# State-space phase: semaphores that announce the low-order halves of the split normalised input

A Trainium2 kernel in raw Bass, reviewed for correctness before it was run.

## The reference

~~~python
import numpy as np
import jax
import jax.numpy as jnp
def _softmax(x, axis=-1):
    return jax.nn.softmax(x, axis=axis)
def _gelu(x):
    return jax.nn.gelu(x, approximate=True)
def _silu(x):
    return jax.nn.silu(x)
def _sigmoid(x):
    return jax.nn.sigmoid(x)
def _layernorm(x, axis=-1, eps=1e-05):
    m = jnp.mean(x, axis=axis, keepdims=True)
    v = jnp.var(x, axis=axis, keepdims=True)
    return (x - m) / jnp.sqrt(v + eps)
def _scatter_add(tgt, idx, src, axis=0):
    return tgt.at[idx].add(src)
def _segment_sum(src, seg, n):
    return jax.ops.segment_sum(src, seg, n)
kernel_name = 'mk_perceiver_d1_seqx_r4_f0b60f'
def setup_inputs(seed: int=0):
    np.random.seed(seed)
    _w = jnp.asarray
    def _rec_inputs():
        import jax
        import jax.numpy as jnp
        _rk = jax.random.key(seed)
        x = 7.22e-05 + 1 * jax.random.normal(jax.random.fold_in(_rk, 1), (64, 32, 256), jnp.float32)
        _lenS = 32 - jax.random.randint(jax.random.fold_in(_rk, 7), (64,), 0, max(1, 32 // 4) + 1, jnp.int32)
        _lenS2 = 257 - jax.random.randint(jax.random.fold_in(_rk, 8), (64,), 0, max(1, 257 // 4) + 1, jnp.int32)
        _ctx_768P = jax.random.normal(jax.random.fold_in(_rk, 11), (64, 16, 192), jnp.float32)
        _ctx_768c = jax.random.dirichlet(jax.random.fold_in(_rk, 511), 0.3 * jnp.ones((16,), jnp.float32), (64, 257))
        _ctx_768t = jnp.einsum('bsk,bkd->bsd', _ctx_768c, _ctx_768P)
        _ctx_768t = _ctx_768t * jax.lax.rsqrt(jnp.mean(jnp.square(_ctx_768t)) + 1e-12) * 0.953939
        ctx_768 = -0.000191848 + 0.999787 * (_ctx_768t + 0.3 * jax.random.normal(jax.random.fold_in(_rk, 611), (64, 257, 192), jnp.float32))
        return (x, ctx_768)
    x, ctx_768 = _rec_inputs()
    def _L0_xattn_setup():
        import jax, jax.numpy as jnp
        import numpy as np
        NUM_HEADS = 16
        CLAMP = 10000.0
        key = jax.random.key(seed)
        ks = jax.random.split(key, 8)
        B, Nq, Nkv, Cq, Ckv = (4, 512, 512, 256, 192)
        s_q = 1.0 / np.sqrt(Cq)
        s_kv = 1.0 / np.sqrt(Ckv)
        return {'query': jax.random.normal(ks[0], (B, Nq, Cq), jnp.float32), 'key_value': jax.random.normal(ks[1], (B, Nkv, Ckv), jnp.float32), 'Wq': jax.random.normal(ks[2], (Cq, Cq), jnp.float32) * s_q, 'bq': jnp.zeros((Cq,), jnp.float32), 'Wk': jax.random.normal(ks[3], (Ckv, Cq), jnp.float32) * s_kv, 'bk': jnp.zeros((Cq,), jnp.float32), 'Wv': jax.random.normal(ks[4], (Ckv, Cq), jnp.float32) * s_kv, 'bv': jnp.zeros((Cq,), jnp.float32), 'Wo': jax.random.normal(ks[5], (Cq, Cq), jnp.float32) * s_q, 'bo': jnp.zeros((Cq,), jnp.float32)}
    _L0_xattn_all = _L0_xattn_setup()
    _L0_xattn_in = {k: v for k, v in _L0_xattn_all.items() if k in ('Wq', 'bq', 'Wk', 'bk', 'Wv', 'bv', 'Wo', 'bo')}
    del _L0_xattn_all
    def _L0_attn_setup():
        import jax, jax.numpy as jnp
        import numpy as np
        B, L, D, H, E, F, STEPS, TOPK = (2, 256, 256, 16, 8, 512, 3, 2)
        HD = D // H
        def layernorm(x, g, b, eps=1e-05):
            m = jnp.mean(x, -1, keepdims=True)
            v = jnp.var(x, -1, keepdims=True)
            return (x - m) * jax.lax.rsqrt(v + eps) * g + b
        def gated_attention(x, Wqkv, Wout, Wgate):
            b, l, d = x.shape
            qkv = (x @ Wqkv).reshape(b, l, 3, H, HD)
            q, k, v = [jnp.moveaxis(qkv[:, :, i], 1, 2) for i in range(3)]
            attn = jax.nn.softmax(jnp.einsum('bhqd,bhkd->bhqk', q, k) * HD ** (-0.5), axis=-1)
            out = jnp.einsum('bhqk,bhkd->bhqd', attn, v)
            out = jnp.moveaxis(out, 1, 2).reshape(b, l, d)
            return out @ Wout * jax.nn.sigmoid(x @ Wgate)
        def ssm(x, Win, cw, cb, Wout):
            xz = x @ Win
            xs, z = jnp.split(xz, 2, axis=-1)
            xt = jnp.swapaxes(xs, 1, 2)
            y = jax.lax.conv_general_dilated(xt, cw, window_strides=(1,), padding=[(3, 0)], dimension_numbers=('NCH', 'OIH', 'NCH'), feature_group_count=D) + cb[None, :, None]
            xc = jax.nn.silu(jnp.swapaxes(y, 1, 2))
            return xc * jax.nn.sigmoid(z) @ Wout
        def moe(x, Wg, W1, W2, W3):
            b, l, d = x.shape
            flat = x.reshape(-1, d)
            probs = jax.nn.softmax(flat @ Wg, axis=-1)
            topp, topi = jax.lax.top_k(probs, TOPK)
            topp = topp / (jnp.sum(topp, -1, keepdims=True) + 1e-08)
            T = flat.shape[0]
            cw = jnp.zeros((T, E), flat.dtype).at[jnp.arange(T)[:, None], topi].add(topp)
            out = jnp.zeros_like(flat)
            for e in range(E):
                h = jax.nn.silu(flat @ W1[e]) * (flat @ W3[e])
                out = out + cw[:, e:e + 1] * (h @ W2[e])
            return out.reshape(b, l, d)
        key = jax.random.key(seed)
        ks = jax.random.split(key, 16)
        def n(k, shape, scale=0.02):
            return jax.random.normal(k, shape, jnp.float32) * scale
        return dict(x=jax.random.normal(ks[0], (B, L, D), jnp.float32), Wr=n(ks[1], (D, 2)), br=jnp.zeros((2,), jnp.float32), step_bias=jnp.zeros((STEPS,), jnp.float32), ln1_g=jnp.ones((D,), jnp.float32), ln1_b=jnp.zeros((D,), jnp.float32), ln2_g=jnp.ones((D,), jnp.float32), ln2_b=jnp.zeros((D,), jnp.float32), ls1=jnp.full((D,), 1e-05, jnp.float32), ls2=jnp.full((D,), 1e-05, jnp.float32), Wqkv=n(ks[2], (D, 3 * D)), Wout=n(ks[3], (D, D)), Wgate=n(ks[4], (D, D)), Win_ssm=n(ks[5], (D, 2 * D)), conv_w=n(ks[6], (D, 1, 4)), conv_b=jnp.zeros((D,), jnp.float32), Wout_ssm=n(ks[7], (D, D)), Wg=n(ks[8], (D, E)), W1=n(ks[9], (E, D, F)), W2=n(ks[10], (E, F, D)), W3=n(ks[11], (E, D, F)))
    _L0_attn_all = _L0_attn_setup()
    _L0_attn_in = {k: v for k, v in _L0_attn_all.items() if k in ('Wr', 'br', 'step_bias', 'ln1_g', 'ln1_b', 'ln2_g', 'ln2_b', 'ls1', 'ls2', 'Wqkv', 'Wout', 'Wgate', 'Win_ssm', 'conv_w', 'conv_b', 'Wout_ssm', 'Wg', 'W1', 'W2', 'W3')}
    del _L0_attn_all
    def _L0_ffn_setup():
        import jax, jax.numpy as jnp
        import numpy as np
        E = 8
        K = 2
        CAP_FACTOR = 1.0
        key = jax.random.key(seed)
        ks = jax.random.split(key, 5)
        B, T, C, H = (4, 512, 256, 1024)
        x = jax.random.normal(ks[0], (B, T, C), dtype=jnp.float32)
        Wr = jax.random.normal(ks[1], (C, E), dtype=jnp.float32) * 0.02
        br = jnp.zeros((E,), jnp.float32)
        W1 = jax.random.normal(ks[2], (E, C, H), dtype=jnp.float32) * 0.02
        b1 = jnp.zeros((E, H), jnp.float32)
        W2 = jax.random.normal(ks[3], (E, H, C), dtype=jnp.float32) * 0.02
        b2 = jnp.zeros((E, C), jnp.float32)
        return {'x': x, 'Wr': Wr, 'br': br, 'W1': W1, 'b1': b1, 'W2': W2, 'b2': b2}
    _L0_ffn_all = _L0_ffn_setup()
    _L0_ffn_in = {k: v for k, v in _L0_ffn_all.items() if k in ('Wr', 'br', 'W1', 'b1', 'W2', 'b2')}
    del _L0_ffn_all
    return {'x': x, 'ctx_768': ctx_768, 'L0_xattn_Wq': _L0_xattn_in['Wq'], 'L0_xattn_bq': _L0_xattn_in['bq'], 'L0_xattn_Wk': _L0_xattn_in['Wk'], 'L0_xattn_bk': _L0_xattn_in['bk'], 'L0_xattn_Wv': _L0_xattn_in['Wv'], 'L0_xattn_bv': _L0_xattn_in['bv'], 'L0_xattn_Wo': _L0_xattn_in['Wo'], 'L0_xattn_bo': _L0_xattn_in['bo'], 'L0_attn_Wr': _L0_attn_in['Wr'], 'L0_attn_br': _L0_attn_in['br'], 'L0_attn_step_bias': _L0_attn_in['step_bias'], 'L0_attn_ln1_g': _L0_attn_in['ln1_g'], 'L0_attn_ln1_b': _L0_attn_in['ln1_b'], 'L0_attn_ln2_g': _L0_attn_in['ln2_g'], 'L0_attn_ln2_b': _L0_attn_in['ln2_b'], 'L0_attn_ls1': _L0_attn_in['ls1'], 'L0_attn_ls2': _L0_attn_in['ls2'], 'L0_attn_Wqkv': _L0_attn_in['Wqkv'], 'L0_attn_Wout': _L0_attn_in['Wout'], 'L0_attn_Wgate': _L0_attn_in['Wgate'], 'L0_attn_Win_ssm': _L0_attn_in['Win_ssm'], 'L0_attn_conv_w': _L0_attn_in['conv_w'], 'L0_attn_conv_b': _L0_attn_in['conv_b'], 'L0_attn_Wout_ssm': _L0_attn_in['Wout_ssm'], 'L0_attn_Wg': _L0_attn_in['Wg'], 'L0_attn_W1': _L0_attn_in['W1'], 'L0_attn_W2': _L0_attn_in['W2'], 'L0_attn_W3': _L0_attn_in['W3'], 'L0_ffn_Wr': _L0_ffn_in['Wr'], 'L0_ffn_br': _L0_ffn_in['br'], 'L0_ffn_W1': _L0_ffn_in['W1'], 'L0_ffn_b1': _L0_ffn_in['b1'], 'L0_ffn_W2': _L0_ffn_in['W2'], 'L0_ffn_b2': _L0_ffn_in['b2']}
def reference(x, ctx_768, L0_xattn_Wq, L0_xattn_bq, L0_xattn_Wk, L0_xattn_bk, L0_xattn_Wv, L0_xattn_bv, L0_xattn_Wo, L0_xattn_bo, L0_attn_Wr, L0_attn_br, L0_attn_step_bias, L0_attn_ln1_g, L0_attn_ln1_b, L0_attn_ln2_g, L0_attn_ln2_b, L0_attn_ls1, L0_attn_ls2, L0_attn_Wqkv, L0_attn_Wout, L0_attn_Wgate, L0_attn_Win_ssm, L0_attn_conv_w, L0_attn_conv_b, L0_attn_Wout_ssm, L0_attn_Wg, L0_attn_W1, L0_attn_W2, L0_attn_W3, L0_ffn_Wr, L0_ffn_br, L0_ffn_W1, L0_ffn_b1, L0_ffn_W2, L0_ffn_b2):
    import jax
    import jax.numpy as jnp
    def _L0_xattn_ref(query, key_value, Wq, bq, Wk, bk, Wv, bv, Wo, bo):
        import jax, jax.numpy as jnp
        import numpy as np
        NUM_HEADS = 16
        CLAMP = 10000.0
        B, Nq, Cq = query.shape
        Nkv = key_value.shape[1]
        H = NUM_HEADS
        D = Cq // H
        scale = D ** (-0.5)
        q = (query @ Wq + bq).reshape(B, Nq, H, D).transpose(0, 2, 1, 3)
        k = (key_value @ Wk + bk).reshape(B, Nkv, H, D).transpose(0, 2, 1, 3)
        v = (key_value @ Wv + bv).reshape(B, Nkv, H, D).transpose(0, 2, 1, 3)
        attn = jnp.einsum('bhqd,bhkd->bhqk', q, k) * scale
        attn = jnp.clip(attn, -CLAMP, CLAMP)
        attn = jax.nn.softmax(attn, axis=-1)
        attn = jnp.where(jnp.any(jnp.isnan(attn)), jnp.asarray(1.0 / Nkv, attn.dtype), attn)
        x = jnp.einsum('bhqk,bhkd->bqhd', attn, v).reshape(B, Nq, Cq)
        return x @ Wo + bo
    def _L0_attn_ref(x, Wr, br, step_bias, ln1_g, ln1_b, ln2_g, ln2_b, ls1, ls2, Wqkv, Wout, Wgate, Win_ssm, conv_w, conv_b, Wout_ssm, Wg, W1, W2, W3):
        import jax, jax.numpy as jnp
        import numpy as np
        B, L, D, H, E, F, STEPS, TOPK = (2, 256, 256, 16, 8, 512, 3, 2)
        HD = D // H
        def layernorm(x, g, b, eps=1e-05):
            m = jnp.mean(x, -1, keepdims=True)
            v = jnp.var(x, -1, keepdims=True)
            return (x - m) * jax.lax.rsqrt(v + eps) * g + b
        def gated_attention(x, Wqkv, Wout, Wgate):
            b, l, d = x.shape
            qkv = (x @ Wqkv).reshape(b, l, 3, H, HD)
            q, k, v = [jnp.moveaxis(qkv[:, :, i], 1, 2) for i in range(3)]
            attn = jax.nn.softmax(jnp.einsum('bhqd,bhkd->bhqk', q, k) * HD ** (-0.5), axis=-1)
            out = jnp.einsum('bhqk,bhkd->bhqd', attn, v)
            out = jnp.moveaxis(out, 1, 2).reshape(b, l, d)
            return out @ Wout * jax.nn.sigmoid(x @ Wgate)
        def ssm(x, Win, cw, cb, Wout):
            xz = x @ Win
            xs, z = jnp.split(xz, 2, axis=-1)
            xt = jnp.swapaxes(xs, 1, 2)
            y = jax.lax.conv_general_dilated(xt, cw, window_strides=(1,), padding=[(3, 0)], dimension_numbers=('NCH', 'OIH', 'NCH'), feature_group_count=D) + cb[None, :, None]
            xc = jax.nn.silu(jnp.swapaxes(y, 1, 2))
            return xc * jax.nn.sigmoid(z) @ Wout
        def moe(x, Wg, W1, W2, W3):
            b, l, d = x.shape
            flat = x.reshape(-1, d)
            probs = jax.nn.softmax(flat @ Wg, axis=-1)
            topp, topi = jax.lax.top_k(probs, TOPK)
            topp = topp / (jnp.sum(topp, -1, keepdims=True) + 1e-08)
            T = flat.shape[0]
            cw = jnp.zeros((T, E), flat.dtype).at[jnp.arange(T)[:, None], topi].add(topp)
            out = jnp.zeros_like(flat)
            for e in range(E):
                h = jax.nn.silu(flat @ W1[e]) * (flat @ W3[e])
                out = out + cw[:, e:e + 1] * (h @ W2[e])
            return out.reshape(b, l, d)
        accumulated = jnp.zeros_like(x)
        remainder = jnp.ones(x.shape[:2] + (1,), x.dtype)
        for step in range(STEPS):
            normed = layernorm(x, ln1_g, ln1_b)
            r = normed @ Wr + br
            alpha = jax.nn.sigmoid(r[..., 0:1])
            halt = jax.nn.sigmoid(r[..., 1:2] + step_bias[step])
            ssm_out = ssm(normed, Win_ssm, conv_w, conv_b, Wout_ssm)
            attn_out = gated_attention(normed, Wqkv, Wout, Wgate)
            blended = ls1 * ((1 - alpha) * ssm_out + alpha * attn_out)
            moe_out = moe(layernorm(x + blended, ln2_g, ln2_b), Wg, W1, W2, W3)
            step_output = x + blended + ls2 * moe_out
            weight = remainder if step == STEPS - 1 else halt * remainder
            accumulated = accumulated + weight * step_output
            remainder = jnp.clip(remainder - weight, 0.0, None)
        return accumulated + x
    def _L0_ffn_ref(x, Wr, br, W1, b1, W2, b2):
        import jax, jax.numpy as jnp
        import numpy as np
        E = 8
        K = 2
        CAP_FACTOR = 1.0
        B, T, C = x.shape
        N = B * T
        xf = x.reshape(N, C)
        logits = xf @ Wr + br
        topv, topi = jax.lax.top_k(logits, K)
        gates = jax.nn.softmax(topv, axis=-1)
        rw = jnp.zeros((N, E), xf.dtype).at[jnp.arange(N)[:, None], topi].set(gates)
        cap = int(N * K / E * CAP_FACTOR)
        sel = jax.nn.one_hot(topi, E, dtype=jnp.int32).sum(1)
        rank = jnp.cumsum(sel, axis=0) - sel
        keep = (sel > 0) & (rank < cap)
        tok = jnp.broadcast_to(jnp.arange(N, dtype=jnp.int32)[:, None], (N, E))
        eid = jnp.broadcast_to(jnp.arange(E, dtype=jnp.int32)[None, :], (N, E))
        rank_c = jnp.where(keep, rank, cap)
        buf = jnp.full((E, cap), N, dtype=jnp.int32)
        buf = buf.at[eid, rank_c].set(tok, mode='drop')
        xpad = jnp.concatenate([xf, jnp.zeros((1, C), xf.dtype)], axis=0)
        xg = xpad[buf]
        h = jax.nn.gelu(jnp.einsum('ecd,edh->ech', xg, W1) + b1[:, None, :], approximate=False)
        out = jnp.einsum('ech,ehd->ecd', h, W2) + b2[:, None, :]
        rw_pad = jnp.concatenate([rw, jnp.zeros((1, E), rw.dtype)], axis=0)
        w = rw_pad[buf, jnp.arange(E, dtype=jnp.int32)[:, None]]
        weighted = out * w[..., None]
        final = jnp.zeros((N + 1, C), xf.dtype).at[buf.reshape(-1)].add(weighted.reshape(-1, C))
        return final[:N].reshape(B, T, C)
    x = x + _L0_xattn_ref(_layernorm(x, axis=-1), ctx_768, L0_xattn_Wq, L0_xattn_bq, L0_xattn_Wk, L0_xattn_bk, L0_xattn_Wv, L0_xattn_bv, L0_xattn_Wo, L0_xattn_bo)
    x = x + _L0_attn_ref(_layernorm(x, axis=-1), L0_attn_Wr, L0_attn_br, L0_attn_step_bias, L0_attn_ln1_g, L0_attn_ln1_b, L0_attn_ln2_g, L0_attn_ln2_b, L0_attn_ls1, L0_attn_ls2, L0_attn_Wqkv, L0_attn_Wout, L0_attn_Wgate, L0_attn_Win_ssm, L0_attn_conv_w, L0_attn_conv_b, L0_attn_Wout_ssm, L0_attn_Wg, L0_attn_W1, L0_attn_W2, L0_attn_W3)
    x = x + _L0_ffn_ref(_layernorm(x, axis=-1), L0_ffn_Wr, L0_ffn_br, L0_ffn_W1, L0_ffn_b1, L0_ffn_W2, L0_ffn_b2)
    return x
_drawn_inputs = setup_inputs
def setup_inputs(seed=0):
    import zlib
    import numpy as np
    out = dict(_drawn_inputs(seed))
    spreads = {'L0_xattn_bq': (0.0, 0.393),
     'L0_xattn_bk': (0.0, 2.0),
     'L0_xattn_bv': (0.0, 0.1),
     'L0_xattn_bo': (0.0, 0.1),
     'L0_attn_br': (0.0, 2.0),
     'L0_attn_step_bias': (0.0, 2.0),
     'L0_attn_ln1_g': (1.0, 0.6),
     'L0_attn_ln1_b': (0.0, 2.0),
     'L0_attn_ln2_g': (1.0, 0.6),
     'L0_attn_ln2_b': (0.0, 2.0),
     'L0_attn_ls1': (9.999999747378752e-06, 0.6),
     'L0_attn_ls2': (9.999999747378752e-06, 0.6),
     'L0_attn_conv_b': (0.0, 2.0),
     'L0_ffn_br': (0.0, 0.319),
     'L0_ffn_b1': (0.0, 0.8),
     'L0_ffn_b2': (0.0, 0.42)}
    factors = {'L0_attn_Wr': 200.0,
     'L0_attn_Wqkv': 200.0,
     'L0_attn_Wout': 200.0,
     'L0_attn_Wgate': 200.0,
     'L0_attn_Win_ssm': 200.0,
     'L0_attn_conv_w': 200.0,
     'L0_attn_Wout_ssm': 176.793,
     'L0_attn_Wg': 64.0,
     'L0_attn_W1': 64.0,
     'L0_attn_W2': 64.0,
     'L0_attn_W3': 64.0,
     'L0_ffn_W1': 2.7}
    for name, (base, spread) in spreads.items():
        noise = np.random.default_rng([zlib.crc32(name.encode()), seed]).standard_normal(out[name].shape)
        drawn = base * np.exp(spread * noise) if base else spread * noise
        out[name] = jnp.asarray(drawn.astype(out[name].dtype))
    for name, factor in factors.items():
        out[name] = (out[name] * factor).astype(out[name].dtype)
    return out
~~~

## The kernel before

This version failed with a semaphore race:

~~~text
SemaphoreRace: PE (I-3028) waits for semaphore $128 sw_nl_ready >= 1, which can be met by DVE (I-3602) (incremented it to 1) and also by Pool (I-3340) (incremented it to 2): on hardware the wait may pass after either.
~~~

Parts that the change does not touch are left out, as marked.

~~~python
from contextlib import ExitStack
import numpy as np
import concourse.bass as bass
from concourse import mybir
F32 = mybir.dt.float32
I32 = mybir.dt.int32
U32 = mybir.dt.uint32
F32R = mybir.dt.float32r
ALU = mybir.AluOpType
ACT = mybir.ActivationFunctionType
AXX = mybir.AxisListType.X
P = 128
B, L, D = 64, 32, 256
S, DC = 257, 192
H, HD = 16, 16
N = B * L
T = N // P
SE = S + 1
G = 4
CLAMP = 10000.0
SCALE = HD ** -0.5
EPS = 1e-5
class Mem:
# ... lines 24 to 30 left out
    def sb(self, name, shape, dt=F32):
        return self.st.enter_context(self.nc.sbuf_tensor(name, shape, dt))
    def ps(self, name, shape, dt=F32):
        return self.st.enter_context(self.nc.psum_tensor(name, shape, dt))
    def sem(self, name):
        self.sems.append(self.nc.alloc_semaphore(name))
# ... lines 37 to 85 left out
def rest_of_context(pool, o, b, par, slot):
    pool.wait_ge(o["ch_ready"], b * 2 + 2)
    pool.tensor_tensor(o["cs"][:, par, 1, :, 0:S], o["ctx"][:, slot, :, par, :], o["cs"][:, par, 0, :, 0:S],
                       ALU.subtract).then_inc(o["cr_ready"], 1)
def query_phase(nc, io, xs, qs, finite, o, xw, csum, eps, load_early):
    with ExitStack() as st:
# ... lines 92 to 132 left out
        def _(pool):
# ... lines 134 to 142 left out
            for n, (a, ws) in enumerate(((xw["Wk"], o["wks"]), (xw["Wv"], o["wvs"]))):
                pool.wait_ge(o["wh_ready"], 3 * n + 2)
                pool.tensor_tensor(ws[:, 1, :], a[:, 0, :], ws[:, 0, :], ALU.subtract).then_inc(o["wl_ready"], 1)
                pool.wait_ge(o["wl_ready"], 2 * n + 1)
                pool.tensor_tensor(ws[64:P, 2, :], a[64:P, 1, :], ws[64:P, 2, :], ALU.subtract).then_inc(o["wl_ready"], 1)
                pool.wait_ge(o["wl_ready"], 2 * n + 2)
            pool.wait_ge(q_stored, 2)
# ... lines 150 to 154 left out
        def _(dve):
            HT = T // 2
# ... lines 157 to 178 left out
            def normalise(c):
                if c >= 2:
                    dve.wait_ge(tp_ready, 2 * c - 2)
                for j in range(4):
                    t = 4 * c + j
                    dve.tensor_scalar(xn[:, c % 2, j, :], xs[:, t, :], mv[:, t, 0:1], rs[:, t:t + 1],
                                      ALU.subtract, ALU.mult).then_inc(xn_ready, 1)
            def store_turned(c):
                if c >= 2:
# ... lines 188 to 279 left out
def cross_attention_phase(nc, io, w, xs, qs, oT, finite, csum, mean, vlx, o, load_late, retired):
    with ExitStack() as st:
# ... lines 282 to 304 left out
        OT = 260
# ... lines 306 to 373 left out
        def _(pe):
# ... lines 375 to 424 left out
            def values(b, par, vs, h):
# ... lines 426 to 430 left out
                for g in (2 * h, 2 * h + 1):
                    for t in range(2):
                        mm = pe.matmul(ob[:, 65 * g:65 * g + 65], pT[:, par, g, t, :], v[:, vs, t, g, :],
                                       start=(g == 0 and t == 0), stop=(g == G - 1 and t == 1), skip_group_check=True)
                if h == 1:
                    mm.then_inc(o_ready, 1)
# ... lines 437 to 480 left out
        def _(pool):
            pool.wait_ge(w.loaded, w.total)
            def queries(b, par):
                if not (static(b) and b < 2):
                    pool.wait_ge(s_ready, b * 2 - 2)
                spread_queries(pool, o, w, qs, b, par)
# ... lines 487 to 492 left out
            def last_value(b, par, vs):
                if static(b):
                    pool.wait_ge(vb_loaded[vs], 16 * (b // 4 + 1))
                else:
                    pool.wait_ge(vb_loaded[vs], b * 4 + (16 - 4 * vs))
                pool.wait_ge(plast_ready, b + 1)
# ... lines 499 to 510 left out
            def step(b, par, slot):
# ... lines 512 to 522 left out
                if static(b):
                    c = b if b < 4 else b - B + 8
                    x = xs[:, T // 8 * c:T // 8 * c + T // 8, :]
                    pool.tensor_tensor(x, x, bo[:].unsqueeze(1).to_broadcast([P, T // 8, D]), ALU.add).then_inc(xs_ready, 1)
# ... lines 527 to 533 left out
        def _(act):
            act.wait_ge(w.loaded, w.total)
            def high_k(b, par, h):
                if not (static(b) and b < 2):
                    act.wait_ge(s_ready, b * 2 - 2)
                act.wait_ge(kp_ready, b * 2 + h + 1)
                act.activation(kT[:, par, 0, h, :], kvp[:, (par + h) % 2, 0:SE], ACT.Identity,
                               bias=bk[:, h:h + 1]).then_inc(kh_ready, 1)
            def high_context(b, par, slot):
                if static(b):
                    act.wait_ge(ctx_loaded[slot], 48 * (b // 4 + 1))
                elif par == 0:
                    act.wait_ge(ctx_loaded[slot], b * 12 + (48 if slot == 0 else 24))
                if not (static(b) and b < 2):
                    act.wait_ge(vp_ready, b - 1)
                for k in range(2):
# ... lines 550 to 556 left out
            def store_v(b, par, vs):
                act.wait_ge(vp_ready, b + 1)
                if not (static(b) and b < 4):
                    act.wait_ge(o_ready, b - 3)
                act.activation(v[:, vs, :, :, 0:64], kvp[:, par, :].rearrange("p (t g c) -> p t g c", t=2, g=G),
# ... lines 562 to 577 left out
        def _(dve):
            dve.wait_ge(w.loaded, w.total)
            def rest_k(b, par, h):
                dve.wait_ge(kh_ready, b * 2 + h + 1)
                dve.scalar_tensor_tensor(out=kT[:, par, 1, h, :], in0=kvp[:, (par + h) % 2, 0:SE], scalar=bk[:, h:h + 1],
                                         in1=kT[:, par, 0, h, :], op0=ALU.add, op1=ALU.subtract,
                                         accum_out=finite[:, bass.ds(b * 2 + h, 1)]).then_inc(kl_ready, 1)
            def clip(b, par, h):
                dve.wait_ge(s_ready, b * 2 + h + 1)
                if h == 0:
                    if not (static(b) and b < 2):
                        dve.wait_ge(ptp_ready, b * 2 - 2)
                        dve.wait_ge(plast_ready, b - 1)
# ... lines 591 to 593 left out
            def bounds(b, par):
                dve.wait_ge(clip_ready, b * 4 + 4)
                if not (static(b) and b < 2):
                    dve.wait_ge(exp_ready, b * 4 - 4)
                dve.tensor_scalar(nm[:, par, :], mx[:, par, :], -CLAMP, None, ALU.max).then_inc(nm_ready, 1)
# ... lines 599 to 602 left out
            def mask_output(b, par):
                dve.wait_ge(o_ready, b + 1)
                o = ob[:, 0:G * 65].rearrange("p (g c) -> p g c", g=G)
                dve.wait_ge(plast_ready, b + 1)
                if not (static(b) and b < 2):
                    dve.wait_ge(on_ready, b - 1)
                dve.tensor_tensor(total[:, par, :], o[:, :, 64], plast[:, par, :], ALU.add).then_inc(total_ready, 1)
                dve.tensor_tensor(om[:, par, :].rearrange("p (g c) -> p g c", g=G), o[:, :, 0:64],
                                  mask64[:].unsqueeze(1).to_broadcast([P, G, 64]), ALU.mult).then_inc(om_ready, 1)
            def invert(b, par):
                dve.wait_ge(total_ready, b + 1)
                if not (static(b) and b < 2):
                    dve.wait_ge(on_ready, b - 1)
                dve.reciprocal(rinv[:, par, :], total[:, par, :]).then_inc(rinv_ready, 1)
            def store_output(b):
                dve.wait_ge(oTp_ready, b + 1)
                if not (static(b) and b == B - 1):
                    dve.wait_ge(o_ready, b + 2)
                dve.tensor_tensor(oT[:, :, bass.ds(b * L, L)], ob[:, OT:OT + 2 * L].rearrange("p (h q) -> p h q", h=2),
# ... lines 622 to 659 left out
def constants():
    p = np.arange(P)
    return {
# ... lines 663 to 669 left out
        "c_route": np.concatenate([
            (p[:, None] < p) - 1.0, np.ones((P, P)), np.tile(p % T != 0, (P, 1)), np.tile(np.arange(E), (P, 1)),
            np.tile(CAP * np.arange(E), (P, 1)), np.tile(CAP * np.arange(1, E + 1), (P, 1)),
            np.tile(P * np.arange(T) - (np.arange(T) == 0), (P, 1)), np.tile(np.arange(J1), (P, 1)), np.tile(p, (P, 1)),
            (P - p)[:, None], (2 * p)[:, None], np.tile(np.arange(2 * T), (P, 1))], axis=1).astype(np.float32),
# ... lines 675 to 677 left out
        "c_maskj": np.tile((np.arange(D) // HD % 4 == np.arange(4)[:, None]).astype(np.float32), (B, 1, 1)),
    }
V2 = 2 * P
NS = N // V2
BS = V2 // L
# ... lines 683 to 701 left out
def merge_phase(nc, w, rc, oT, finite, mean, xs, xin, nT, idle, base, base_written, base_added, load_early, split_high, split_low):
    with ExitStack() as st:
# ... lines 704 to 737 left out
        XA = 3
        CUT = (0, 2, 4, 8, 12, 16)
        def chunks_before(t):
            return sum(c <= t for c in CUT[:-1])
        def by_act(i):
            return (0, 1, 2, 3) if i < 2 else (2, 3)
        def by_dve(i):
            return () if i < 2 else (0, 1)
        @block.sync
        def _(sp):
# ... lines 748 to 789 left out
        def _(dve):
# ... lines 791 to 825 left out
            def normalise(dst, a, t, ready):
                dve.tensor_scalar(dst[:, t, :], xs[:, t, :], mv[:, t, 0:1], rs[:, a, t:t + 1],
                                  ALU.subtract, ALU.mult).then_inc(ready, 1)
            guard(0)
            guard(1)
# ... lines 831 to 851 left out
        def _(act):
# ... lines 853 to 856 left out
            def normalise(dst, a, t, ready):
                act.activation(dst[:, t, :], xs[:, t, :], ACT.Identity, bias=shift[:, a, t:t + 1],
                               scale=rs[:, a, t:t + 1]).then_inc(ready, 1)
            def store_turned(i):
                for k in range(2):
                    act.wait_ge(tp_ready, 2 * i + k + 1)
                    act.activation(nT[:, k, GT * P * i:GT * P * i + GT * P], tp[:, i % 2, k, :], ACT.Identity,
                                   bias=b1[:, k:k + 1], scale=g1[:, k:k + 1]).then_inc(nT_stored, 1)
            act.wait_ge(w.loaded, w.total)
            act.activation(first[:], g1[:, 0:1], ACT.Sqrt)
            split_high(act)
            root(0)
            act.wait_ge(shift_ready, 1)
            for i in (0, 1):
                for j in by_act(i):
                    normalise(xh, 1, GT * i + j, ha_ready)
            for t in range(XA):
                normalise(xin, 0, t, xa_ready)
            root(1)
            store_turned(0)
            act.wait_ge(shift_ready, 2)
            for i in (2, 3):
                for j in by_act(i):
                    normalise(xh, 1, GT * i + j, ha_ready)
            for i in (1, 2, 3):
                store_turned(i)
        return p.sems
def state_space_weights(io, m, mw):
    w = Early(m, "sw_")
    for name, shape in (("cw", [P, 2, 4]), ("cb", [P, 2])):
        w.add(name, shape, (whole, io[name]))
    w.add("br", [P, 2], (whole, io["br"].partition_broadcast(P)))
    w.tensors["ls1"] = mw["ls1"]
    w.add("Wgr", [P, 2, D + 2], (lambda t: t[:, :, 0:D], by_rows(io["Wgate"])),
          (lambda t: t[:, :, D:D + 2], by_rows(io["Wr"])))
    for name, n in (("Wzx", 2 * D), ("Wos", D)):
        w.add(name, [P, 2, n], (whole, by_rows(io[name])))
    return w
def state_space_parts(m, place):
    zx, gr, n = 2 * 2 * 2 * D, 2 * 2 * (D + 2), 2 * 2 * 2 * V2
    def there(name, shape, at, dt):
        return m.nc.alloc_sbuf_tensor_at(name, shape, dt, offset=place + 4 * at)
    return {"zx": there("sw_zx_parts", [P, 2, 2, 2 * D], 0, F32R), "gr": there("sw_gr_parts", [P, 2, 2, D + 2], zx, F32R),
            "nS": there("sw_n_parts", [P, 2, 2, 2, V2], zx + gr, F32R), "y": there("ss_y", [P, 2, 2, V2], zx + gr + n, F32),
            "sz": there("ss_sz", [P, 2, 2, V2], zx + gr + n + 4 * V2, F32), "high": m.sem("sw_high"), "low": m.sem("sw_low"),
            "nh_ready": m.sem("sw_nh_ready"), "nl_ready": m.sem("sw_nl_ready")}
def high_state_space_weights(act, w, parts):
    act.wait_ge(w.loaded, w.total)
    for a, b in ((w["Wzx"], parts["zx"]), (w["Wgr"], parts["gr"])):
        act.activation(b[:, 0], a[:], ACT.Copy).then_inc(parts["high"], 1)
def rest_of_state_space_weights(dve, w, parts, n):
    dve.wait_ge(parts["high"], 1 + n // 2)
    if n < 2:
        dve.tensor_tensor(parts["zx"][:, 1, n], w["Wzx"][:, n], parts["zx"][:, 0, n], ALU.subtract).then_inc(parts["low"], 1)
    else:
        dve.tensor_tensor(parts["gr"][:, 1], w["Wgr"][:], parts["gr"][:, 0], ALU.subtract).then_inc(parts["low"], 1)
def state_space_phase(nc, w, parts, nT, xb_, sg, r_all, base_added, load_early):
    with ExitStack() as st:
        p = Mem(nc, st)
        wos, cw, cb, br = [w[n] for n in ("Wos", "cw", "cb", "br")]
        wzx, wgr, nS, y, sz = [parts[n] for n in ("zx", "gr", "nS", "y", "sz")]
        xp = p.sb("ss_xp", [P, 2, 2, BS, L + 3])
        sy = p.sb("ss_sy", [P, 2, V2])
        yz = p.sb("ss_yz", [P, 2, V2])
        gT = p.sb("ss_gT", [P, 2, 2, V2])
        ls1 = w["ls1"]
        beta = p.sb("ss_beta", [P, 2, 2])
        zb = p.ps("ss_zb", [P, 2, V2])
        xb = p.ps("ss_xb", [P, 2, V2])
        gb = p.ps("ss_gb", [P, 2, 512])
        ob = p.ps("ss_ob", [P, 2, D])
        pad_ready = p.sem("ss_pad_ready")
        z_ready = p.sem("ss_z_ready")
        x_ready = p.sem("ss_x_ready")
        g_ready = p.sem("ss_g_ready")
        o_ready = p.sem("ss_o_ready")
        z_stored = p.sem("ss_z_stored")
        x_stored = p.sem("ss_x_stored")
        g_stored = p.sem("ss_g_stored")
        r_stored = p.sem("ss_r_stored")
        o_stored = p.sem("ss_o_stored")
        conv = p.sem("ss_conv")
        sy_ready = p.sem("ss_sy_ready")
        yz_ready = p.sem("ss_yz_ready")
        gT_ready = p.sem("ss_gT_ready")
        wosl_ready = p.sem("ss_wosl_ready")
        beta_ready = p.sem("ss_beta_ready")
        block = st.enter_context(nc.Block(no_gpsimd_drain=True))
        TERMS = [(k, a, b) for a, b in ((0, 0), (1, 0), (0, 1)) for k in range(2)]
        def steps(eng, step):
            for s in range(2):
                step(s, s)
            with eng.Fori(1, NS // 2 - 1) as i:
                for j in range(2):
                    step(i * 2 + j, j)
            for s in range(NS - 2, NS):
                step(s, s % 2)
        def static(s):
            return isinstance(s, int)
        @block.sync
        def _(sp):
            load_early(sp)
        @block.tensor
        def _(pe):
            pe.wait_ge(w.loaded, w.total)
            pe.wait_ge(parts["low"], 3)
            def output(s, par):
                pe.wait_ge(wosl_ready, 1)
                pe.wait_ge(gT_ready, s + 1)
                pe.wait_ge(o_stored, s * 2)
                for t in range(2):
                    for k in range(2):
                        mm = pe.matmul(ob[:, t, :], gT[:, par, k, P * t:P * t + P], wos[:, k, :],
                                       start=(k == 0), stop=(k == 1))
                mm.then_inc(o_ready, 1)
            def step(s, par):
                pe.wait_ge(parts["nh_ready"], s + 1)
                for bank, o, ready, stored in ((xb, 0, x_ready, x_stored), (zb, D, z_ready, z_stored)):
                    pe.wait_ge(stored, s)
                    for h in range(2):
                        for n, (k, a, b) in enumerate(TERMS):
                            if bank is xb and h == 0 and n == 4:
                                pe.wait_ge(parts["nl_ready"], s + 1)
                            mm = pe.matmul(bank[:, h, :], wzx[:, a, k, o + P * h:o + P * h + P], nS[:, par, b, k, :],
                                           start=(n == 0), stop=(n == 5))
                    mm.then_inc(ready, 1)
                pe.wait_ge(g_stored, s)
                pe.wait_ge(r_stored, s)
                for t in range(2):
                    for n, (k, a, b) in enumerate(TERMS):
                        mm = pe.matmul(gb[:, t, 0:D + 2], nS[:, par, a, k, P * t:P * t + P], wgr[:, b, k, :],
                                       start=(n == 0), stop=(n == 5))
                mm.then_inc(g_ready, 1)
                if not isinstance(s, int) or s >= 1:
                    output(s - 1, 1 - par)
            steps(pe, step)
            output(NS - 1, 1)
        @block.gpsimd
        def _(pool):
            def low_part(s, par):
                pool.wait_ge(parts["nh_ready"], s + 1)
                pool.tensor_tensor(nS[:, par, 1], nT[:, :, bass.ds(s * V2, V2)], nS[:, par, 0], ALU.subtract
                                   ).then_inc(parts["nl_ready"], 1)
            def step(s, par):
                if not static(s) or s < NS - 1:
                    low_part(s + 1, 1 - par)
                pool.wait_ge(conv, s * 8 + 8)
                pool.wait_ge(z_stored, s + 1)
                pool.wait_ge(gT_ready, s)
                pool.tensor_tensor(yz[:], y[:, par], sz[:, par], ALU.mult).then_inc(yz_ready, 1)
                pool.wait_ge(yz_ready, s + 1)
                pool.wait_ge(sy_ready, s + 1)
                if not static(s) or s >= 2:
                    pool.wait_ge(o_ready, s - 1)
                pool.tensor_tensor(gT[:, par], yz[:], sy[:], ALU.mult).then_inc(gT_ready, 1)
            pool.memset(xp[:, :, :, :, 0:3].rearrange("p a h b q -> p (a h b) q"), 0.0).then_inc(pad_ready, 1)
            pool.wait_ge(w.loaded, w.total)
            pool.tensor_tensor(wos[:], wos[:], ls1[:].unsqueeze(1).to_broadcast([P, 2, D]), ALU.mult).then_inc(wosl_ready, 1)
            steps(pool, step)
        @block.scalar
        def _(act):
            act.wait_ge(w.loaded, w.total)
            def high_part(s, par):
                if not static(s) or s >= 2:
                    act.wait_ge(g_ready, s - 1)
                act.activation(nS[:, par, 0], nT[:, :, bass.ds(s * V2, V2)], ACT.Copy).then_inc(parts["nh_ready"], 1)
            def step(s, par):
                if not static(s) or s < NS - 1:
                    high_part(s + 1, 1 - par)
                act.wait_ge(x_ready, s + 1)
                if not static(s) or s >= 2:
                    act.wait_ge(conv, s * 8 - 8)
                act.activation(xp[:, par, :, :, 3:], xb[:].rearrange("p h (b q) -> p h b q", q=L), ACT.Copy).then_inc(x_stored, 1)
                act.wait_ge(z_ready, s + 1)
                if not static(s) or s >= 2:
                    act.wait_ge(yz_ready, s - 1)
                act.activation(sz[:, par], zb[:], ACT.Sigmoid).then_inc(z_stored, 1)
                act.wait_ge(g_ready, s + 1)
                act.activation(sg[:, bass.ds(s * 2, 2), :], gb[:, :, 0:D], ACT.Sigmoid).then_inc(g_stored, 1)
                act.wait_ge(conv, s * 8 + 8)
                act.wait_ge(gT_ready, s)
                act.activation(sy[:], y[:, par], ACT.Sigmoid).then_inc(sy_ready, 1)
                act.wait_ge(r_stored, s + 1)
                if not isinstance(s, int) or s >= 2:
                    act.wait_ge(o_stored, s * 2 - 2)
                act.activation(beta[:, par, :], r_all[:, bass.ds(s * 2, 2), 0], ACT.Sigmoid, scale=-1.0).then_inc(beta_ready, 1)
            high_part(0, 0)
            steps(act, step)
        @block.vector
        def _(dve):
            dve.wait_ge(w.loaded, w.total)
            dve.wait_ge(parts["nh_ready"], 1)
            dve.tensor_tensor(nS[:, 0, 1], nT[:, :, 0:V2], nS[:, 0, 0], ALU.subtract).then_inc(parts["nl_ready"], 1)
            dve.wait_ge(pad_ready, 1)
            def output(s, par):
                if isinstance(s, int) and s == 0:
                    dve.wait_ge(base_added, 16 * NG)
                dve.wait_ge(o_ready, s + 1)
                dve.wait_ge(beta_ready, s + 1)
                for t in range(2):
                    x = xb_[:, bass.ds(s * 2 + t, 1), :].rearrange("p t c -> p (t c)")
                    dve.scalar_tensor_tensor(out=x, in0=ob[:, t, :], scalar=beta[:, par, t:t + 1], in1=x,
                                             op0=ALU.mult, op1=ALU.add).then_inc(o_stored, 1)
            def step(s, par):
                dve.wait_ge(x_stored, s + 1)
                if not static(s) or s >= 2:
                    dve.wait_ge(yz_ready, s - 1)
                    dve.wait_ge(sy_ready, s - 1)
                yv = y[:, par].rearrange("p h (b q) -> p h b q", q=L)
                for n in range(4):
                    if n == 2:
                        dve.wait_ge(g_stored, s + 1)
                        dve.tensor_tensor(r_all[:, bass.ds(s * 2, 2), :], gb[:, :, D:D + 2],
                                          br[:].unsqueeze(1).to_broadcast([P, 2, 2]),
                                          ALU.add).then_inc(r_stored, 1)
                    for h in range(2):
                        src, tap = xp[:, par, h, :, 3 - n:3 - n + L], cw[:, h, 3 - n:4 - n]
                        if n == 0:
                            ins = dve.tensor_scalar(yv[:, h], src, tap, cb[:, h:h + 1], ALU.mult, ALU.add)
                        else:
                            dve.wait_ge(conv, s * 8 + (2 * n - 1 + h))
                            ins = dve.scalar_tensor_tensor(out=yv[:, h], in0=src, scalar=tap, in1=yv[:, h],
                                                           op0=ALU.mult, op1=ALU.add)
                        ins.then_inc(conv, 1)
                if not isinstance(s, int) or s >= 1:
                    output(s - 1, 1 - par)
            steps(dve, step)
            output(NS - 1, 1)
        return p.sems
def add_share(pool, base, share, i):
    g = slice(GT * i, GT * i + GT)
    return pool.dma_start(base[0:N, :].rearrange("(p t) d -> p t d", p=P)[:, g, :], share[:, g, :], accum_op=ALU.add)
def self_attention_weights(io, m, rc, mw):
    w = Early(m, "aw_")
    w.add("c_mask8", [P, 8], (whole, io["c_mask8"]))
    w.tensors.update(c_ident=rc["ident"], ls1=mw["ls1"])
    for name, n in (("Wqk2", 2 * D), ("Wv2", D), ("Wout2", D)):
        w.add(name, [P, 2, n], (whole, by_rows(io[name])))
    return w
def self_attention_phase(nc, w, rc, nT, sg, r_all, alpha, xb, stats, idle, ws, base, base_added, load_late, retired):
    with ExitStack() as st:
# ... lines 1098 to 1100 left out
        wqk, wv, wout, ls1 = [w[n] for n in ("Wqk2", "Wv2", "Wout2", "ls1")]
        nS = p.sb("sa_nS", [P, 2, P])
        qkT = p.sb("sa_qkT", [P, 2, 4, P])
        kbd = idle[:].rearrange("p (s b h) c -> p s b h c", s=2, b=4)
# ... lines 1105 to 1120 left out
        S_ = {n: p.sem("sa_" + n) for n in names.split()}
# ... lines 1122 to 1139 left out
        def place_v(eng, bs, par, ready):
            for b in bs:
                for j in range(4):
                    dst = vbd[L * j:L * j + L, par, b, :, HD * j:HD * j + HD]
                    src = vb[L * b:L * b + L, 0:D].rearrange("k (g j d) -> k g j d", g=G, j=4)[:, :, j, :]
                    if ready is va_placed:
                        eng.activation(dst, src, ACT.Copy).then_inc(ready, 1)
                    else:
                        eng.tensor_copy(dst, src).then_inc(ready, 1)
        @block.sync
# ... lines 1150 to 1152 left out
        def _(pe):
            pe.wait_ge(w.loaded, w.total)
            pe.wait_ge(woutl_ready, 1)
            def step(t, par):
                if there(t, -1):
                    if there(t, 0):
                        pe.wait_ge(qk_stored, t + 1)
                    for c in range(4):
                        for k in range(2):
                            mm = pe.matmul(qkb[:, c, :], wqk[:, k, P * c:P * c + P],
                                           nT[:, k, bass.ds((t + 1) * P, P)], start=(k == 0), stop=(k == 1))
                    mm.then_inc(qk_ready, 1)
                if there(t, 1):
# ... lines 1166 to 1180 left out
                if there(t, -1):
# ... lines 1182 to 1185 left out
                    for k in range(2):
                        mm = pe.matmul(vb[:, 0:D], nS[:, k, :], wv[:, k, :], start=(k == 0), stop=(k == 1))
                    mm.then_inc(v_ready, 1)
                if there(t, 2):
# ... lines 1190 to 1210 left out
        def _(pool):
# ... lines 1212 to 1214 left out
            def step(t, par):
# ... lines 1216 to 1228 left out
                if there(t, 2):
# ... lines 1230 to 1233 left out
                    pool.tensor_tensor(x, att, x, ALU.add).then_inc(xb_ready, 1)
                if isinstance(t, int) and t == T - 1:
                    pool.wait_ge(sg_ready, T - GT)
                    for i in range(NG - 1):
# ... lines 1238 to 1240 left out
        def _(act):
# ... lines 1242 to 1253 left out
            def step(t, par):
                if there(t, -1):
                    if there(t, 0):
                        act.wait_ge(v_ready, t + 1)
                    act.activation(nS[:], nT[:, :, bass.ds((t + 1) * P, P)], ACT.Copy).then_inc(nS_ready, 1)
                    act.wait_ge(qk_ready, t + 2)
                    if there(t, 1):
# ... lines 1261 to 1281 left out
        def _(dve):
# ... lines 1283 to 1292 left out
            link(dve.tensor_tensor(w1[:], halt[:, 1, :], rem[:, 0, :], ALU.mult))
            link(dve.tensor_tensor(rem[:, 1, :], rem[:, 0, :], w1[:], ALU.subtract))
            link(dve.tensor_scalar(rem[:, 1, :], rem[:, 1, :], 0.0, None, ALU.max))
            link(dve.tensor_tensor(w1[:], halt[:, 0, :], w1[:], ALU.add))
            link(dve.tensor_tensor(ws[:], w1[:], rem[:, 1, :], ALU.add))
            dve.wait_ge(vbd_zeroed, 1)
            def step(t, par):
                if there(t, 0):
# ... lines 1301 to 1306 left out
                    dve.tensor_tensor(es[:], scores, mx[:].unsqueeze(2).to_broadcast([P, H, L]),
                                      ALU.subtract).then_inc(es_ready, 1)
                if there(t, 2):
                    c = t - 2
# ... lines 1311 to 1333 left out
E = 8
F1 = 512
F2 = 1024
CAP = 2 * N // E
J1 = 39
J2 = 2 * N // P
GA = 4
EMPTY = 4 * N
BF16 = mybir.dt.bfloat16
ROUTE = (("prefix", P), ("ones", P), ("reset", P), ("iota", E), ("first", E), ("limit", E), ("steps", T),
# ... lines 1344 to 1374 left out
NG, GT = 4, T // 4
NH, HT = 2, T // 2
def first_router_phase(nc, io, rc, eps, x, stats, rows, xh, lg, share, base, base_added, top, sel, sel_ready):
    with ExitStack() as st:
# ... lines 1379 to 1414 left out
        def turned(eng, i):
            eng.wait_ge(xTa_ready, i + 1 if i + 1 < NG else NG + 1)
            eng.wait_ge(xTd_ready, min(i + 1, NG - 1))
        block = st.enter_context(nc.Block(no_gpsimd_drain=True))
# ... lines 1419 to 1497 left out
        def _(dve):
# ... lines 1499 to 1510 left out
            def normalise(i):
                for j in by_dve:
                    t = GT * i + j
                    dve.tensor_scalar(xh[:, t, :], x[:, t, :], mv[:, t, 0:1], rs[:, t:t + 1],
                                      ALU.subtract, ALU.mult).then_inc(xd_ready, 1)
            def store_turned(i):
                dve.wait_ge(tp_ready, 2 * i + 2)
# ... lines 1518 to 1535 left out
def route_phase(nc, pre, rc, top, sel, sel_ready, weight, te, source, target, place_of, lg, capped, load, early_work, scalar_work, gather, rows=None,
                first=None):
    J, M2 = J2 if capped else J1, 2 * T
    with ExitStack() as st:
# ... lines 1540 to 1612 left out
        def _(dve):
# ... lines 1614 to 1617 left out
            if capped:
                dve.tensor_tensor(z[:], top[:, :, 1], top[:, :, 0], ALU.subtract).then_inc(exp_in, 1)
                dve.wait_ge(exp_out, 1)
                link(dve.tensor_scalar(t1[:], z[:], 1.0, None, ALU.add))
                link(dve.reciprocal(weight[:, :, 0], t1[:]))
                dve.tensor_tensor(weight[:, :, 1], z[:], weight[:, :, 0], ALU.mult).then_inc(weight_ready, 1)
            else:
                dve.tensor_tensor(lg[:], lg[:], top[:, :, 0:1].to_broadcast([P, T, E]), ALU.subtract).then_inc(exp_in, 1)
                dve.tensor_tensor(z[:], top[:, :, 1], top[:, :, 0], ALU.subtract).then_inc(exp_in, 1)
            dve.wait_ge(sel_ready, 1)
            dve.wait_ge(rank_ready, 1)
# ... lines 1629 to 1712 left out
def rest_w3_of(dve, b, e):
    dve.wait_ge(b["w3h_ready"], e + 1)
    dve.tensor_tensor(b["w13l"][:, 4 * e + 2:4 * e + 4, :], b["w13"][:, 4 * e + 2:4 * e + 4, :], b["w3h"][:, 2 * e:2 * e + 2, :],
                      ALU.subtract).then_inc(b["w3l_ready"], 1)
EARLY = 3
HIGH = {0: (6,), 1: (7,)}
REST1 = {0: (3,), 1: (4,), 2: (5,), 3: (6,), 4: (7,)}
REST3 = {0: (2, 3), 1: (4,), 2: (5,), 3: (6,), 5: (7,)}
def first_experts_phase(nc, rc, rows, base, shares, source, target, place_of, te, b, weight, lg, ws):
    with ExitStack() as st:
# ... lines 1723 to 1803 left out
        PARTS = ((0, 0), (1, 0), (0, 1))
# ... lines 1805 to 1895 left out
        def _(dve):
# ... lines 1897 to 1904 left out
            def rest_w1(e):
                dve.wait_ge(w1h_ready, e + 1)
                dve.tensor_tensor(w13l[:, 4 * e:4 * e + 2, :], w13[:, 4 * e:4 * e + 2, :], w1h[:, 2 * e:2 * e + 2, :],
                                  ALU.subtract).then_inc(w1l_ready, 1)
            def rest_w2(j, par):
                e = dve.value_load(te[0:1, bass.ds(j, 1)], min_val=0, max_val=E - 1)
                dve.wait_ge(w2h_ready, j + 1)
                dve.tensor_tensor(w2s[:, par, 1], w2[:, bass.ds(e * 4, 4), :], w2s[:, par, 0], ALU.subtract).then_inc(w2l_ready, 1)
            def rest_x(j, par):
                dve.wait_ge(xh_ready, j + 1)
                dve.tensor_tensor(xTs[:, par, 1], xT[:], xTs[:, par, 0], ALU.subtract).then_inc(xl_ready, 1)
            def step(j, par):
                if there(j, 1):
                    dve.wait_ge(hh_ready, j)
                    dve.tensor_tensor(hTs[:, 1], hb[:], hTs[:, 0], ALU.subtract).then_inc(hl_ready, 1)
                if there(j, -1):
                    rest_x(j + 1, 1 - par)
# ... lines 1922 to 1930 left out
                if there(j, 1):
                    dve.wait_ge(yb_ready, j)
                    dve.wait_ge(share_loaded[1 - par], ((j - 1) // 2 + 1) * 16 if static(j) else j * 8 + (0 if par == 0 else 8))
                    if not static(j) or j >= 3:
                        dve.wait_ge(y_added, j * 16 - 32)
# ... lines 1936 to 1950 left out
def second_router_phase(nc, io, rc, eps, base, x2, rows, xa, xb, top, sel, sel_ready):
    with ExitStack() as st:
# ... lines 1953 to 2089 left out
        def _(dve):
# ... lines 2091 to 2109 left out
            def normalise(i):
                for j in by_dve(i):
                    t = GT * i + j
                    dve.tensor_scalar(xh[:, t, :], x2[:, t, :], mv[:, t, 0:1], rs[:, t:t + 1],
                                      ALU.subtract, ALU.mult).then_inc(xd_ready, 1)
            def pick(h):
                dve.wait_ge(lq_ready, 2 * h + 2)
# ... lines 2117 to 2155 left out
def second_experts_phase(nc, io, rc, rows, x2, source, target, first, b):
    ST = CAP // P
    M = F2 // P
    HB = 4
# ... lines 2160 to 2164 left out
    with ExitStack() as st:
# ... lines 2166 to 2225 left out
        PARTS = ((0, 0), (0, 1), (1, 0))
        @block.tensor
        def _(pe):
# ... lines 2229 to 2235 left out
            def turn_x(e, par):
                pe.wait_ge(x_loaded[par], uses(e, par, 16 * ST) - (16 * ST if par == 0 else 0))
                for k in range(2):
                    pe.wait_ge(xl_ready, e * 2)
# ... lines 2240 to 2316 left out
        def _(pool):
# ... lines 2318 to 2328 left out
            def choose_weights(e, par):
# ... lines 2330 to 2332 left out
                else:
                    pool.wait_ge(x_loaded[par], uses(e, par, 16 * ST) - (16 * ST if par == 0 else 0))
                if e >= 1:
                    pool.wait_ge(ws_ready, e)
# ... lines 2337 to 2358 left out
        def _(dve):
            def rest_w1(e, par):
                for k in range(2):
                    dve.wait_ge(w1h_ready, e * 2 + (k + 1))
                    dve.tensor_tensor(w1s[:, 1, k, :], w1[:, par, k, :], w1s[:, 0, k, :], ALU.subtract).then_inc(w1l_ready, 1)
            def rest_w2(e, par):
                for c in range(2):
                    m = slice(M // 2 * c, M // 2 * c + M // 2)
                    dve.wait_ge(w2h_ready, e * 2 + (c + 1))
                    dve.tensor_tensor(w2s[:, par, 1, m, :], w2[:, par, m, :], w2s[:, par, 0, m, :], ALU.subtract).then_inc(w2l_ready, 1)
            def split_first():
                dve.wait_ge(t_ready, 1)
                dve.tensor_copy(xTs[:, 0, 0, :], tb[:, 0, :]).then_inc(xh_ready, 1)
                dve.wait_ge(xh_ready, 1)
                dve.tensor_tensor(xTs[:, 1, 0, :], tb[:, 0, :], xTs[:, 0, 0, :], ALU.subtract).then_inc(xl_ready, 1)
                dve.wait_ge(first_high, 1)
                dve.tensor_tensor(xTs[:, 1, 1, :], tb[:, 1, :], xTs[:, 0, 1, :], ALU.subtract).then_inc(xl_ready, 1)
                dve.sem_inc(xh_ready, 1)
            def split_x(e, par):
# ... lines 2378 to 2381 left out
                for k in range(2):
                    dve.wait_ge(xh_ready, e * 2 + (k + 1))
                    dve.tensor_tensor(xTs[:, 1, k, :], tb[:, k, :], xTs[:, 0, k, :], ALU.subtract).then_inc(xl_ready, 1)
            def step(e, par):
                if not (static(e) and e == 0):
                    dve.wait_ge(yb_ready, e * ST)
                for f in range(M):
                    dve.wait_ge(h_ready, e * M + (f + 1))
                    dve.tensor_copy(hTs[:, 0, f, :], h[:, f % HB, :]).then_inc(hh_ready, 1)
                    dve.wait_ge(hh_ready, e * M + (f + 1))
                    dve.tensor_tensor(hTs[:, 1, f, :], h[:, f % HB, :], hTs[:, 0, f, :], ALU.subtract).then_inc(hl_ready, 1)
                if not static(e) or e + 1 < E:
                    split_x(e + 1, 1 - par)
# ... lines 2395 to 2411 left out
def build_program(nc, io):
    with ExitStack() as st:
        m = Mem(nc, st)
        rows1 = nc.dram_tensor("rows1", (N, D), F32, kind="Internal").ap()
        rows2 = nc.dram_tensor("rows2", (N, D + 2), F32, kind="Internal").ap()
        shares = nc.dram_tensor("shares", (2 * N, 1), F32, kind="Internal").ap()
        vlx = nc.dram_tensor("vlx", (B, 4, D), F32, kind="Internal").ap()
        base = nc.dram_tensor("base", (N + P, D), F32, kind="Internal").ap()
# ... lines 2420 to 2510 left out
def kernel(**inputs):
# ... lines 2512 to 2539 left out
    for name, v in arrays.items():
        ins["in_" + name] = v
        io[name] = nc.dram_tensor("in_" + name, v.shape, mybir.dt.from_np(v.dtype), kind="ExternalInput").ap()
    io["out"] = nc.dram_tensor("out_x", (N, D), F32, kind="ExternalOutput").ap()
# ... lines 2544 to 2547 left out
~~~

## The change

The state-space phase splits each 256-token slice of `nT` into a rounded F32R part and a remainder, so that three F32R matmul passes give close to fp32 precision. DVE computes the remainder of slice 0 and Pool computes those of slices 1 to 7, one step ahead of PE. The change gives DVE's single remainder its own semaphore, `first_nl_ready`, so that `nl_ready` is raised by Pool alone. PE waits for the first in step 0 and for `nl_ready >= s` in every later step.

~~~diff
--- before.py
+++ after.py
@@ -898,9 +898,10 @@
         return m.nc.alloc_sbuf_tensor_at(name, shape, dt, offset=place + 4 * at)
     return {"zx": there("sw_zx_parts", [P, 2, 2, 2 * D], 0, F32R), "gr": there("sw_gr_parts", [P, 2, 2, D + 2], zx, F32R),
             "nS": there("sw_n_parts", [P, 2, 2, 2, V2], zx + gr, F32R), "y": there("ss_y", [P, 2, 2, V2], zx + gr + n, F32),
             "sz": there("ss_sz", [P, 2, 2, V2], zx + gr + n + 4 * V2, F32), "high": m.sem("sw_high"), "low": m.sem("sw_low"),
-            "nh_ready": m.sem("sw_nh_ready"), "nl_ready": m.sem("sw_nl_ready")}
+            "nh_ready": m.sem("sw_nh_ready"), "nl_ready": m.sem("sw_nl_ready"),
+            "first_nl_ready": m.sem("sw_first_nl_ready")}
 def high_state_space_weights(act, w, parts):
     act.wait_ge(w.loaded, w.total)
     for a, b in ((w["Wzx"], parts["zx"]), (w["Wgr"], parts["gr"])):
         act.activation(b[:, 0], a[:], ACT.Copy).then_inc(parts["high"], 1)
@@ -975,9 +976,12 @@
                     pe.wait_ge(stored, s)
                     for h in range(2):
                         for n, (k, a, b) in enumerate(TERMS):
                             if bank is xb and h == 0 and n == 4:
-                                pe.wait_ge(parts["nl_ready"], s + 1)
+                                if static(s) and s == 0:
+                                    pe.wait_ge(parts["first_nl_ready"], 1)
+                                else:
+                                    pe.wait_ge(parts["nl_ready"], s)
                             mm = pe.matmul(bank[:, h, :], wzx[:, a, k, o + P * h:o + P * h + P], nS[:, par, b, k, :],
                                            start=(n == 0), stop=(n == 5))
                     mm.then_inc(ready, 1)
                 pe.wait_ge(g_stored, s)
@@ -1045,9 +1049,9 @@
         @block.vector
         def _(dve):
             dve.wait_ge(w.loaded, w.total)
             dve.wait_ge(parts["nh_ready"], 1)
-            dve.tensor_tensor(nS[:, 0, 1], nT[:, :, 0:V2], nS[:, 0, 0], ALU.subtract).then_inc(parts["nl_ready"], 1)
+            dve.tensor_tensor(nS[:, 0, 1], nT[:, :, 0:V2], nS[:, 0, 0], ALU.subtract).then_inc(parts["first_nl_ready"], 1)
             dve.wait_ge(pad_ready, 1)
             def output(s, par):
                 if isinstance(s, int) and s == 0:
                     dve.wait_ge(base_added, 16 * NG)
~~~

## The check

The check is the build for the chip, then a run in the instruction-level simulator with its race detector on. The run must end, and the outputs must be finite and agree with the reference within bounds. The ways it can end:

A. it passes
B. a data race: two accesses to the same memory (SBUF, PSUM or DRAM) that nothing orders, a PSUM bank conflict among them
C. a semaphore race: a wait that different increments can meet, or an increment or clear that is not ordered with a wait and can change what the wait sees
D. deadlock or hang: instructions wait on each other for ever, whether the build finds the cycle, the simulator stops, or the run times out
E. NaN or inf turns up in an output or on the way
F. wrong values: finite, but they differ from the reference by more than the check allows
G. a read of memory that was never written or still holds another tile's data, or an access out of bounds
H. the build refuses the kernel: no space, an operand or instruction that the hardware rules do not allow, or a check of the builder such as low-precision accumulation
I. the chip stops the program with an error

## The review, before the run

The sizes are `NS = 2048 / 256 = 8`. `steps` therefore runs s = 0 and 1 unrolled, then `Fori(1, 3)` for s = 2 to 5, then s = 6 and 7 unrolled.

**Counts on the two semaphores.** `first_nl_ready` gets one increment, from DVE before its steps. It has one wait, in PE step 0 (`static(s) and s == 0`).

`nl_ready` is raised by `low_part(s + 1, ...)` in Pool steps 0 to 6. That is seven increments, the k-th for slice k. PE waits `>= s`: 1 in step 1, 2 to 5 in the loop, then 6 and 7. Every wait is met exactly by the increment for its own slice. One engine raises the semaphore in program order, so no second increment can stand in. The old ambiguity, with DVE's and Pool's increments unordered on one counter, is gone.

**Place of the wait.** `TERMS` lists (0,0), (1,0), (0,1), each for two k, so b = 1 first appears at n = 4. The wait sits there, in xb with h = 0. The zb matmuls and the gb matmuls, which read `nS[:, par, a]`, follow it in PE order.

**Reuse of `nS`.** Pool's `low_part(2)` overwrites the `nS[:, 0, 1]` that DVE wrote and PE step 0 read. The ordering chain has four links:
- DVE raises `first_nl_ready`.
- PE step 0 raises `g_ready` to 1.
- ACT's `high_part(2)` waits `g_ready >= 1` and raises `nh_ready` to 3.
- Pool waits `nh_ready >= 3`.

In general `high_part(s)` waits `g_ready >= s - 1`, which means step s-2 is finished with that half. Pool's `low_part(1)` may run beside DVE's first subtract, but it writes `nS[:, 1, 1]`, which is disjoint.

**Deadlock.** PE step 0 needs `low >= 3`, `nh_ready >= 1` and DVE's subtract. DVE needs only `w.loaded` and `nh_ready >= 1` for that, and ACT calls `high_part(0, 0)` before its steps. In the steady state PE step s needs Pool to have entered step s-1. That needs Pool, ACT and DVE through step s-2, which depend on PE no later than step s-1. ACT's wait for `conv` is safe because DVE's wait at n == 2 is on `g_stored`, which ACT raises earlier in the same step.

**Other buffers.**
- `xp`: ACT waits `conv >= 8s - 8`, the end of step s-2. Safe.
- `sz`: ACT waits `yz_ready >= s - 1`. Safe.
- `y`: DVE waits both `yz_ready` and `sy_ready` at s-1. Safe.
- `sy` and `yz`: both wait `gT_ready >= s`. Safe.
- `gT`: Pool waits `o_ready >= s - 1`. Safe.
- `beta`: ACT waits `o_stored >= 2s - 2`, with two increments per step. Safe.
- In-place `yv`: the wait for `8s + 2n - 1 + h` names exactly the previous tap of the same half. Safe.

**PSUM.** `xb` and `zb` are released by `x_stored` and `z_stored`. DVE reads `gb` only after `g_stored >= s + 1`, so it cannot meet ACT's sigmoid in the bank, and PE waits for both `g_stored` and `r_stored`. `ob` is held by `o_ready` and `o_stored`. The two halves of a bank are whole accumulation groups one after the other, so a later `start` harms nothing.

**Types and values.** The DVE subtract is shape [P, 2, 256] throughout. It writes F32R as `rest_of_state_space_weights` already does. The change alters no arithmetic.

**Least trusted.** Two matters outside the visible lines carry the remaining risk. One is the extra semaphore: it joins `m`, and the Trainium skill's overview gives 256 per core. The reported `$128` does not suggest exhaustion, but the total live count and the code that retires semaphores are not shown. The other is the later phases, which the earlier stop may have kept from being checked.

A 86%, B 4%, C 4%, D 2%, E 0.5%, F 1.5%, G 0.5%, H 1%, I 0.5%.

Forecast: A.

## The result

The version passed the check.

## Why

**The two raisers are apart.** The earlier run stopped because PE's wait for `sw_nl_ready >= 1` could be met by a DVE or by a Pool increment. In that code DVE raised it once for slice 0, after `nh_ready >= 1`. Pool's first `low_part(1, 1)` needed, besides `w.loaded`, only `nh_ready >= 2`, which ACT raises at the head of its step 0. Nothing ordered these two.

Had Pool come first, PE could have read `nS[:, 0, 1]` before DVE wrote it. Now DVE raises `first_nl_ready` and Pool alone raises `nl_ready`, in program order. The earlier failure against this pass, with only these lines changed, decides that this was the cause.

**The threshold moved with the split.** Pool raises `nl_ready` in its steps 0 to 6, seven times, for slices 1 to 7. PE waits `pe.wait_ge(parts["nl_ready"], s)` for s = 1 to 7, so wait s needs the increment for slice s. Had `s + 1` stayed, step 7 would have waited for 8 on a semaphore that ends at 7, and the kernel would have hung (not run).

**Step 0 has its own branch.** `if static(s) and s == 0` takes PE to `first_nl_ready`. Without the branch, step 0 would wait for `nl_ready >= 0`, which holds at once. PE could then read the low part while DVE still writes it (not run). Loop values of `s` are not Python integers, so s = 2 to 5 take the other branch, as they should.

**The first low part is not overwritten early.** Pool's `low_part(2, 0)` writes the same `nS[:, 0, 1]`. It waits for `nh_ready >= 3`. ACT gives that third increment in `high_part(2, 0)`, after `act.wait_ge(g_ready, s - 1)`, here 1. PE raises `g_ready` to 1 after the last matmul of step 0 that reads `nS`, and PE had waited for DVE's increment before. The chain therefore orders DVE's write, PE's reads and Pool's write. The `g_ready` wait inside `high_part(2, 0)` repeats one that ACT has already passed: ACT's step 0 waits for `g_ready >= 1` before the sigmoid of `gb`, and `high_part(2, 0)` comes after that in ACT's program.

**The wait stands before every reader.** `TERMS` reaches b = 1 first at n = 4, and the wait is there for `bank is xb and h == 0`. The other low-part reads, in `xb` with h = 1, in `zb` and in `gb`, come later in PE's program. Moving it into the `zb` pass would leave `xb` reading without an order (not run).

**No new cycle.** The DVE subtract needs only `w.loaded` and `nh_ready >= 1`. ACT gives the latter in `high_part(0, 0)` before its steps. For step s >= 1, Pool's `low_part(s, ...)` stands at the head of Pool's step s - 1 and asks for nothing from PE's step s.

**What stays open.** The pass shows that one more semaphore could be allocated, but not how many are left. It does not say whether the later phases hold for other inputs, nor how near the outputs are to the bounds.

## On a chip

The pass covers ordering in the simulator and values against the reference, not the chip's own arithmetic. The Trainium skill's page "ScalarE: Activation LUTs" says that the engine evaluates piecewise cubics from tables generated to per-function error budgets, and nothing shown tells whether the simulator reproduces those, or the chip's rounding to F32R, bit for bit.

## The review in hindsight

The forecast was right. The step that decided it was the count: "That is seven increments, the k-th for slice k", set against PE's waits of 1 to 7, with the remark that one engine raises the semaphore in program order. This closes two ways in which splitting a semaphore can go wrong, a second raiser and a threshold off by one.

The second useful step was the four-link chain for the reuse of `nS[:, 0, 1]`. Pool waits for DVE's increment neither before the split nor after it; the chain shows the order between DVE's write and Pool's `low_part(2)` through PE's wait, `g_ready` and `nh_ready`.

The doubts it kept, on the live count of semaphores and on the later phases, concern lines left out above and were fairly marked as such. No real flaw is found.

## What to carry to other kernels

When two engines raise one counter and nothing orders their increments, a wait for a low value does not say which engine has finished. Give each engine its own semaphore, or order the increments. After such a split, count again: each threshold drops by those of the moved increments that it counted, and the trip they served needs its own wait. Then check that the buffer's next writer is still ordered after the first writer and its readers.
